# A change to a kernel

A Trainium2 kernel in raw Bass. Each change is traced through the code before it is run; then its result is given, and at the end why.

## The inputs

The reference program's inputs, by name, type and shape:

~~~text
x: float32 [64, 256, 256]
adj: int32 [64, 256, 256]
L0_gnn_W1: float32 [256, 256]
L0_gnn_a1: float32 [512, 1]
L0_gnn_W2: float32 [256, 256]
L0_gnn_a2: float32 [512, 1]
L0_gnn_w_ff1: float32 [256, 1024]
L0_gnn_b_ff1: float32 [1024]
L0_gnn_w_ff2: float32 [1024, 256]
L0_gnn_b_ff2: float32 [256]
L0_gnn_g_ln1: float32 [256]
L0_gnn_b_ln1: float32 [256]
L0_gnn_g_ln2: float32 [256]
L0_gnn_b_ln2: float32 [256]
L1_gnn_Wq: float32 [256, 256]
L1_gnn_bq: float32 [256]
L1_gnn_Wk: float32 [256, 256]
L1_gnn_bk: float32 [256]
L1_gnn_Wv: float32 [4, 256, 256]
L1_gnn_bv: float32 [4, 256]
L1_gnn_Wo: float32 [256, 256]
L1_gnn_bo: float32 [256]
L1_gnn_W1: float32 [256, 1024]
L1_gnn_b1: float32 [1024]
L1_gnn_W2: float32 [1024, 256]
L1_gnn_b2: float32 [256]
L1_gnn_g1: float32 [256]
L1_gnn_beta1: float32 [256]
L1_gnn_g2: float32 [256]
L1_gnn_beta2: float32 [256]
~~~

## The kernel

This version passes the check below. Parts that the changes do not touch are left out, as marked.

~~~python
import concourse.bass as bass
from concourse import mybir
from contextlib import ExitStack
class Event:
    def __init__(self, sem, per_graph):
        self.sem, self.per_graph = sem, per_graph
    def __call__(self, g, n):
        return self.sem, g * self.per_graph + n
def adj_seq_kernel(nc: bass.Bass, x, xT, adjT, p0, p1, out):
    f32, f32r, i32 = mybir.dt.float32, mybir.dt.float32r, mybir.dt.int32
    ALU, ACT, AX = mybir.AluOpType, mybir.ActivationFunctionType, mybir.AxisListType
    B, N, D = x.shape
    P = 128
    C = D // P
    assert N == D == C * P
    U = p0["w_ff1"].shape[1]
    UC = U // P
    R = p1["Wv"].shape[0]
    RA = 2
    XR = R - RA + 1
    H = 8
    DH = D // H
    HG = P // DH
    SCALE = 1.0 / float(DH) ** 0.5
    ALPHA, NEG, EPS = 0.2, -9000000000000000.0, 1e-5
    WE = D + 2
    ctx = ExitStack()
    with ctx:
        def sb(name, shape, dt=f32, c=ctx):
            return c.enter_context(nc.sbuf_tensor(name, shape, dt))
        def pair(name, shape, c=ctx):
            return sb(name + "_hi", shape, f32r, c), sb(name + "_lo", shape, f32r, c)
        def staged_pair(name, full_name, shape):
            hi, first = sb(name + "_hi", shape, f32r), ExitStack()
            full = sb(full_name, shape, f32, first)
            first.close()
            return (hi, sb(name + "_lo", shape, f32r)), full
        def ps(name, shape):
            return ctx.enter_context(nc.psum_tensor(name, shape, f32))
        def event(name, per_graph):
            return Event(ctx.enter_context(nc.semaphore(name)), per_graph)
        def value(t):
            return (t if isinstance(t, bass.AP) else t[:]).bitcast(f32)
        gat_w = [pair(f"gat_w{l}", [P, C, WE]) for l in range(2)]
        up_w = [pair(f"up_w{l}", [P, C, U]) for l in range(2)]
        down_w = [pair(f"down_w{l}", [P, UC, D]) for l in range(2)]
        q_w, k_w, o_w = pair("q_w", [P, C, D]), pair("k_w", [P, C, D]), sb("o_w", [P, C, D])
        v_w = pair("v_w", [P, C, R * D])
# ... lines 49 to 52 left out
        shift_col = [sb(f"shift_col{n}", [P, C]) for n in range(3)]
        up_bias = [sb(f"up_bias{l}", [P, UC]) for l in range(2)]
        qk_bias = sb("qk_bias", [P, 2, C])
        ident = sb("ident", [P, P])
# ... lines 57 to 61 left out
        raw_up = [sb(f"raw_up{l}", [P, C, U], c=raw_ctx) for l in range(2)]
        raw_down = [sb(f"raw_down{l}", [P, UC, D], c=raw_ctx) for l in range(2)]
        raw_qk = [sb(f"raw_{n}", [P, C, D], c=raw_ctx) for n in "qk"]
        raw_v = sb("raw_v", [P, C, R * D], c=raw_ctx)
        raw_next = [sb(f"raw_next{n}", [P, D], c=raw_ctx) for n in range(3)]
        raw_ctx.close()
        prob = [sb(f"prob{hg}", [P, HG, C, N]) for hg in range(2)]
        masked = sb("masked", [P, 2, HG, C * N])
        hid, hid_full = staged_pair("hid", "hid_full", [P, UC, N])
        v_sb = sb("v_sb", [P, C, R * D])
        ao, rec_rows, rec_wide = sb("ao", [P, C, N]), sb("rec_rows", [P, C, N]), sb("rec_wide", [P, 2, C, P])
# ... lines 73 to 91 left out
        more_flag = sb("more_flag", [1, 1], i32)
        s_least = sb("s_least", [P, 2 * HG * C])
        s_sum, s_rec = sb("s_sum", [P, 2 * HG * C]), sb("s_rec", [P, 2 * HG * C])
        ps_g = ps("ps_g", [P, 2, 512])
        ps_f = ps("ps_f", [P, 1, 512])
        ps_ao = ps("ps_ao", [P, 1, 512])
        ps1 = ps("ps1", [P, 4, 512])
        prep_a = event("prep_a", 0)
        prep_v = event("prep_v", 0)
# ... lines 101 to 117 left out
        h1_hi, h1_lo = event("h1_hi", 1), event("h1_lo", 1)
        ysum = [event(f"ysum{n}", 1) for n in range(4)]
        stat_set = [event(f"stat_set{n}", 2) for n in range(4)]
        mv_set = [event(f"mv_set{n}", 2) for n in range(4)]
# ... lines 122 to 127 left out
        hT_lo = [event(f"hT_lo{n}", 1) for n in range(3)]
        up_done = [event(f"up_done{l}", UC // 2) for l in range(2)]
        hid_set = [event(f"hid_set{l}", UC) for l in range(2)]
        hid_hi = [event(f"hid_hi{l}", UC // 2) for l in range(2)]
        hid_lo = [event(f"hid_lo{l}", UC // 2) for l in range(2)]
        down_done = [event(f"down_done{l}", 1) for l in range(2)]
        adj_top_set, adj_reaches_set = event("adj_top_set", 1), event("adj_reaches_set", 1)
# ... lines 135 to 140 left out
        s_least_set = event("s_least_set", 4)
        prob_set = event("prob_set", 4 * HG)
        s_rec_set, rec_wide_set = event("s_rec_set", 4), event("rec_wide_set", 2)
        prob_turned = event("prob_turned", 2 * HG)
        probT_set = event("probT_set", 2 * HG)
        masked_set, masked_more_set = event("masked_set", 4), event("masked_more_set", 4 * XR)
        outside_set = event("outside_set", 4)
# ... lines 148 to 151 left out
        def sp_features(sp, g):
            if not isinstance(g, int) or g > 0:
                sp.wait_ge(*wh_done(g - 1, 4))
            sp.dma_start(xT_in[:], xT[g].rearrange("(k p) n -> p k n", p=P)).then_inc(xT_loaded.sem, 16)
        def sp_edges0(sp, g):
            if not isinstance(g, int) or g > 0:
                sp.wait_ge(*g_least_set(g - 1, 4))
            sp.dma_start(adj0_in[:], adjT[g].rearrange("(k p) n -> p k n", p=P)).then_inc(adj0_loaded.sem, 16)
        def sp_nodes(sp, g):
            if not isinstance(g, int) or g > 0:
                sp.wait_ge(*turned[0](g - 1, 1))
                sp.wait_ge(*res_set[0](g - 1, 1))
            sp.dma_start(norm[0][:], x[g].rearrange("(k p) n -> p k n", p=P)).then_inc(x_loaded.sem, 16)
        def sp_edges1(sp, g):
            if not isinstance(g, int) or g > 0:
                sp.wait_ge(*masked_set(g - 1, 4))
                sp.wait_ge(*masked_more_set(g - 1, 4 * XR))
            sp.dma_start(adj1_in[:], adjT[g].rearrange("(k p) n -> p k n", p=P)).then_inc(adj1_loaded.sem, 16)
        def sp_store(sp, g):
            sp.wait_ge(*res_set[3](g, 2))
            sp.dma_start(out[g].rearrange("(k p) n -> p k n", p=P), norm[3][:]).then_inc(stored.sem, 16)
        def sp_body(sp, t, gat, att1, ff1):
            if gat:
                sp_features(sp, t + 3)
                sp_edges0(sp, t + 3)
                sp_nodes(sp, t + 3)
            if att1:
                sp_edges1(sp, t + 1)
            if ff1:
                sp_store(sp, t - 1)
        def product(ps_out, left, right, first, last):
            nc.tensor.matmul(ps_out, left[0], right[0], start=first, stop=False)
            nc.tensor.matmul(ps_out, left[0], right[1], start=False, stop=False)
            return nc.tensor.matmul(ps_out, left[1], right[0], start=False, stop=last)
        more = {}
        def cut(halves, *index):
            return tuple(h[(slice(None), *index)] for h in halves)
        def nodes(c):
            return slice(c * P, (c + 1) * P)
        WH1 = slice(WE, WE + P)
        def pe_gat_rows(pe, g, l):
            if l == 0:
                pe.wait_ge(*x_hi(g, 1))
                pe.wait_ge(*x_lo(g, 1))
                if not isinstance(g, int) or g > 0:
                    pe.wait_ge(*hT_lo[0](g - 1, 1))
            else:
                pe.wait_ge(*h1_hi(g, 1))
                pe.wait_ge(*h1_lo(g, 1))
            for k in range(C):
                last = product(ps_g[:, 0, 0:WE], cut(gT, k, nodes(0)), cut(gat_w[l], k), k == 0, k == C - 1)
            last.then_inc(wh_done.sem, 1)
        def pe_gat_cols(pe, g, l):
            for k in range(C):
                last = product(ps_g[:, 1, 0:WE], cut(gT, k, nodes(1)), cut(gat_w[l], k), k == 0, k == C - 1)
            last.then_inc(wh_done.sem, 1)
        def pe_gat_wh1(pe, g, l):
            pe.wait_ge(*wh12_set(g, l + 1))
            for i in range(C):
                last = nc.tensor.transpose(ps_g[:, i, WH1], wh12[:, i, 1:2].broadcast_to([P, P]), ident[:])
            last.then_inc(wh1_done.sem, 1)
        def pe_gat_mix(pe, g, l):
            pe.wait_ge(*wh_lo(g, l + 1))
            pe.wait_ge(*att_lo(g, 2 * l + 2))
            left, right = (wh, att_s) if l == 0 else (att_s, wh)
            for i in range(C):
                for k in range(C):
                    last = product(ps_g[:, 0, i * 256:(i + 1) * 256], cut(left, k, nodes(i)), cut(right, k),
                                   k == 0, k == C - 1)
            last.then_inc(mix_done.sem, 1)
        turn_bank = [ps_g[:, 1, :], ps_f[:, 0, :], ps_ao[:, 0, :]]
        def pe_turn(pe, g, n):
            pe.wait_ge(*norm_set[n](g, 2))
            for i in range(C):
                for f in range(C):
                    last = nc.tensor.transpose(turn_bank[n][:, f * N + i * P:f * N + (i + 1) * P],
                                               norm[n][:, i, nodes(f)], ident[:])
            last.then_inc(turned[n].sem, 1)
        ff_in = [0, 2]
        def pe_up(pe, g, l, m):
            if m == 0:
                pe.wait_ge(*hT_hi[ff_in[l]](g, 1))
                pe.wait_ge(*hT_lo[ff_in[l]](g, 1))
                if l == 1 and (not isinstance(g, int) or g < B - 2):
                    pe.wait_ge(*hT_lo[1](g + 2, 1))
                elif l == 1 and g > 0:
                    pe.wait_ge(*ysum[3](g - 1, 1))
                if l == 0 and (not isinstance(g, int) or g > 2):
                    pe.wait_ge(*ysum[3](g - 3, 1))
            else:
                pe.wait_ge(*hid_set[l](g, 2 * m))
            for u in range(2):
                for k in range(C):
                    last = product(ps_f[:, 0, u * N:(u + 1) * N], cut(up_w[l], k, nodes(2 * m + u)),
                                   cut(hT[ff_in[l]], k), k == 0, k == C - 1)
            last.then_inc(up_done[l].sem, 1)
        def pe_down(pe, g, l, i, half):
            if i == 0 and half == 0:
                pe.wait_ge(*hid_set[l](g, UC))
            for k in range(half * UC // 2, (half + 1) * UC // 2):
                if i == 0 and k % 2 == 0:
                    pe.wait_ge(*hid_lo[l](g, k // 2 + 1))
                last = product(ps_f[:, 0, i * D:(i + 1) * D], cut(hid, k, nodes(i)), cut(down_w[l], k),
                               k == 0, k == UC - 1)
            if i == C - 1 and half == 1:
                last.then_inc(down_done[l].sem, 1)
        def pe_qk(pe, g):
            pe.wait_ge(*hT_hi[1](g, 1))
            pe.wait_ge(*hT_lo[1](g, 1))
            if not isinstance(g, int) or g > 0:
                pe.wait_ge(*probT_set(g - 1, HG + 2))
            for b, w in enumerate((q_w, k_w)):
                for c in range(C):
                    for k in range(C):
                        last = product(ps1[:, b, c * N:(c + 1) * N], cut(w, k, nodes(c)), cut(hT[1], k),
                                       k == 0, k == C - 1)
                last.then_inc(qk_done.sem, 1)
        V_PARTS = [(0, 0), (1, 0), (0, 1), (1, 1)]
        def v_product(g, n):
            j, rr = V_PARTS[n]
            for k in range(C):
                last = product(ps_ao[:, 0, :], cut(hT[1], k, nodes(j)), cut(v_w, k, slice(rr * 512, rr * 512 + 512)),
                               k == 0, k == C - 1)
            return last
        def pe_reach(pe, g):
            pe.wait_ge(*adj_reaches_set(g, 1))
            if not isinstance(g, int) or g > 0:
                pe.wait_ge(*hT_lo[2](g - 1, 1))
            nc.tensor.matmul(ps_ao[0:1, 0, 0:1], adj_reaches[:], adj_reaches[:], start=True,
                             stop=True).then_inc(reach_counted.sem, 1)
        def pe_v(pe, g, n):
            if n == 0:
                pe.wait_ge(*flag_set(g, 1))
            if n:
                pe.wait_ge(*v_set(g, n))
            v_product(g, n).then_inc(v_done.sem, 1)
        def pe_flag(pe, g):
            pe.wait_ge(*flag_set(g, 1))
            pe.sem_inc(gate_t.sem, 1)
            more["pe"] = pe.value_load(more_flag[0:1, 0:1])
        def pe_v_more(pe, g):
            with pe.If(more["pe"] > 0):
                for n in range(2):
                    pe.wait_ge(*(v_more_set(g, 1) if n else v_set(g, 2)))
                    v_product(g, 2 + n).then_inc(v_more_done.sem, 1)
            with pe.Else():
                pe.sem_inc(v_more_done.sem, 2)
        def pe_scores(pe, g, hg):
            if hg == 0:
                pe.wait_ge(*qk_set(g, 4))
                if not isinstance(g, int) or g > 0:
                    pe.wait_ge(*probT_set(g - 1, 2 * HG))
            else:
                pe.wait_ge(*probT_set(g, HG))
            for i in range(C):
                for h in range(HG):
                    rows = slice(h * DH, (h + 1) * DH)
                    last = nc.tensor.matmul(ps1[:, h, i * N:(i + 1) * N], qk[rows, 0, hg, nodes(i)],
                                            qk[rows, 1, hg, :], start=True, stop=True)
            last.then_inc(s_done.sem, 1)
        def pe_prob_turn(pe, g, hg, m):
            for h in (2 * m, 2 * m + 1):
                if h % 2 == 0:
                    pe.wait_ge(*prob_set(g, C * (hg * HG + h + 2)))
                for i in range(C):
                    for j in range(C):
                        last = nc.tensor.transpose(ps1[:, h, j * N + i * P:j * N + (i + 1) * P],
                                                   prob[hg][:, h, i, nodes(j)], ident[:])
                last.then_inc(prob_turned.sem, 1)
        def av_product(hg, r, weights, first, last):
            for j in range(C):
                for h in range(HG):
                    col = r * D + hg * P + h * DH
                    done = nc.tensor.matmul(ps_ao[h * DH:(h + 1) * DH, 0, hg * N:(hg + 1) * N],
                                            v_sb[:, j, col:col + DH], weights(h, j),
                                            start=(first and j == 0), stop=(last and j == C - 1),
                                            skip_group_check=True)
            return done
        def masked_keys(hg):
            return lambda h, j: masked[:, hg, h, j * N:(j + 1) * N]
        def pe_rec_rows(pe, g, hg):
            pe.wait_ge(*rec_wide_set(g, hg + 1))
            for i in range(C):
                nc.tensor.transpose(ps_ao[:, 0, (1 - hg) * N + i * P:(1 - hg) * N + (i + 1) * P],
                                    rec_wide[:, hg, i, :], ident[:])
        def pe_av_all(pe, g, hg):
            if hg == 0:
                pe.wait_ge(*v_set(g, 2))
                pe.wait_ge(*v_more_set(g, 2))
            else:
                pe.wait_ge(*ao_set(g, 1))
            pe_rec_rows(pe, g, hg)
            pe.wait_ge(*probT_set(g, (hg + 1) * HG))
            av_product(hg, 0, lambda h, j: prob[hg][:, h, j, :], True, False).then_inc(av_done.sem, 1)
        def pe_av_one(pe, g, hg):
            pe.wait_ge(*masked_set(g, 2 * hg + 2))
            av_product(hg, 1, masked_keys(hg), False, True).then_inc(av_done.sem, 1)
        def pe_av_more(pe, g, hg):
            with pe.If(more["pe"] > 0):
                for e in range(XR):
                    pe.wait_ge(*masked_more_set(g, 2 * (hg * XR + e) + 2))
                    av_product(hg, RA + e if e < XR - 1 else 0, masked_keys(hg), False,
                               e == XR - 1).then_inc(av_more_done.sem, 1)
            with pe.Else():
                pe.sem_inc(av_more_done.sem, XR)
        def pe_wo(pe, g):
            pe.wait_ge(*ao_set(g, 2))
            for i in range(C):
                for k in range(C):
                    last = nc.tensor.matmul(ps_ao[:, 0, i * D:(i + 1) * D], ao[:, k, nodes(i)], o_w[:, k, :],
                                            start=(k == 0), stop=(k == C - 1))
            last.then_inc(wo_done.sem, 1)
        def pe_body(pe, t, gat, ff0, att1, ff1):
            a, b, c, d = t + 1, t, t + 2, t - 1
            if att1:
                pe_qk(pe, b)
            if ff0:
                pe_up(pe, a, 0, 0)
            if att1:
                pe_scores(pe, b, 0)
            if ff0:
                pe_up(pe, a, 0, 1)
            if gat:
                pe_gat_rows(pe, c, 0)
            if ff1:
                pe_wo(pe, d)
            if ff0:
                pe_up(pe, a, 0, 2)
            if gat:
                pe_gat_cols(pe, c, 0)
                pe_gat_wh1(pe, c, 0)
            if att1:
                pe_prob_turn(pe, b, 0, 0)
            if ff0:
                pe_up(pe, a, 0, 3)
            if att1:
                pe_prob_turn(pe, b, 0, 1)
                pe_scores(pe, b, 1)
            if ff0:
                pe_down(pe, a, 0, 0, 0)
            if ff0:
                pe_down(pe, a, 0, 0, 1)
            if ff1:
                pe_turn(pe, d, 2)
            if gat:
                pe_gat_mix(pe, c, 0)
            if ff0:
                pe_down(pe, a, 0, 1, 0)
                pe_down(pe, a, 0, 1, 1)
            if att1:
                pe_reach(pe, b)
            if gat:
                pe_gat_rows(pe, c, 1)
                pe_gat_cols(pe, c, 1)
                if isinstance(t, int) and t == -2:
                    pe_setup(pe)
                pe_gat_wh1(pe, c, 1)
            if att1:
                pe_v(pe, b, 0)
                pe_flag(pe, b)
                pe_prob_turn(pe, b, 1, 0)
                pe_v(pe, b, 1)
                pe_v_more(pe, b)
            if ff0:
                pe_turn(pe, a, 1)
            if att1:
                pe_prob_turn(pe, b, 1, 1)
                pe_av_all(pe, b, 0)
            if ff1:
                pe_up(pe, d, 1, 0)
            if att1:
                pe_av_one(pe, b, 0)
                pe_av_more(pe, b, 0)
            if ff1:
                pe_up(pe, d, 1, 1)
            if gat:
                pe_gat_mix(pe, c, 1)
            if ff1:
                pe_up(pe, d, 1, 2)
            if att1:
                pe_av_all(pe, b, 1)
            if ff1:
                pe_up(pe, d, 1, 3)
            if att1:
                pe_av_one(pe, b, 1)
            if ff1:
                pe_down(pe, d, 1, 0, 0)
            if att1:
                pe_av_more(pe, b, 1)
            if ff1:
                pe_down(pe, d, 1, 0, 1)
                pe_down(pe, d, 1, 1, 0)
            if gat:
                pe_turn(pe, c, 0)
            if ff1:
                pe_down(pe, d, 1, 1, 1)
        def act_gat_pre(act, g, l):
            act.wait_ge(*wh1_done(g, l + 1))
            for j in range(C):
                act.activation(score[:, j, :].rearrange("p (i n) -> p i n", n=P), ps_g[:, :, WH1], ACT.Identity,
                               bias=wh12[:, j, 0:1]).then_inc(pre_set.sem, 1)
        def act_gat_wh(act, g, l):
            act.wait_ge(*wh1_done(g, l + 1))
            act.activation(wh[0][:], ps_g[:, :, 0:D], ACT.Copy).then_inc(wh_hi.sem, 1)
        def act_gat_exp(act, g, l):
            act.wait_ge(*g_least_set(g, 2 * l + 2))
            for j in range(C):
                act.activation(score[:, j, :], score[:, j, :], ACT.Exp, bias=g_least[:, j:j + 1], scale=-1.0,
                               accum_out=g_sum[:, j:j + 1]).then_inc(att_set.sem, 1)
        def act_h1(act, g):
            act.wait_ge(*mix_done(g, 1))
            act.activation(gT[0][:].rearrange("p c n -> p (c n)"), ps_g[:, 0, :], ACT.Copy).then_inc(h1_hi.sem, 1)
        def act_turned(act, g, n):
            act.wait_ge(*turned[n](g, 1))
            act.activation(hT[n][0][:].rearrange("p c n -> p (c n)"), turn_bank[n], ACT.Copy).then_inc(hT_hi[n].sem, 1)
        def act_hidden(act, g, l, m):
            act.wait_ge(*up_done[l](g, m + 1))
            for u in range(2):
                act.activation(hid_full[:, 2 * m + u, :], ps_f[:, 0, u * N:(u + 1) * N],
                               ACT.Relu if l == 0 else ACT.Gelu,
                               bias=up_bias[l][:, 2 * m + u:2 * m + u + 1]).then_inc(hid_set[l].sem, 1)
            act.wait_ge(*hid_set[l](g, 2 * m + 2))
            act.activation(hid[0][:, 2 * m:2 * m + 2, :], hid_full[:, 2 * m:2 * m + 2, :], ACT.Copy).then_inc(hid_hi[l].sem, 1)
        def act_qk(act, g):
            for b in range(2):
                act.wait_ge(*qk_done(g, b + 1))
                for c in range(C):
                    act.activation(qk[:, b, c, :], ps1[:, b, c * N:(c + 1) * N], ACT.Identity,
                                   bias=qk_bias[:, b, c:c + 1]).then_inc(qk_set.sem, 1)
        def act_prob(act, g, hg, m):
            for h in (2 * m, 2 * m + 1):
                if h % 2 == 0:
                    act.wait_ge(*s_least_set(g, 2 * hg + h // 2 + 1))
                for i in range(C):
                    col = (hg * HG + h) * C + i
                    act.activation(prob[hg][:, h, i, :], ps1[:, h, i * N:(i + 1) * N], ACT.Exp,
                                   bias=s_least[:, col:col + 1], scale=-1.0,
                                   accum_out=s_sum[:, col:col + 1]).then_inc(prob_set.sem, 1)
        def act_prob_turned(act, g, hg, m):
            for h in (2 * m, 2 * m + 1):
                act.wait_ge(*prob_turned(g, hg * HG + h + 1))
                act.activation(prob[hg][:, h, :, :].rearrange("p c n -> p (c n)"), ps1[:, h, :],
                               ACT.Copy).then_inc(probT_set.sem, 1)
        def act_ao(act, g, hg):
            act.wait_ge(*av_done(g, 2 * hg + 2))
            act.wait_ge(*av_more_done(g, (hg + 1) * XR))
            act.activation(rec_rows[:, hg, :], ps_ao[:, 0, (1 - hg) * N:(2 - hg) * N],
                           ACT.Copy).then_inc(rec_rows_set.sem, 1)
        def act_body(act, t, gat, ff0, att1, ff1):
            a, b, c, d = t + 1, t, t + 2, t - 1
            if att1:
                act_qk(act, b)
            if ff0:
                act_hidden(act, a, 0, 0)
            if att1:
                act_prob(act, b, 0, 0)
            if ff0:
                act_hidden(act, a, 0, 1)
            if att1:
                act_prob(act, b, 0, 1)
            if ff0:
                act_hidden(act, a, 0, 2)
            if att1:
                act_prob_turned(act, b, 0, 0)
            if gat:
# ... lines 517 to 526 left out
            if gat:
                act_h1(act, c)
                if isinstance(t, int) and t == -2:
                    act_setup(act)
            if ff1:
                act_turned(act, d, 2)
            if att1:
# ... lines 534 to 541 left out
            if ff0:
                act_turned(act, a, 1)
            if ff1:
                act_hidden(act, d, 1, 0)
            if att1:
                act_ao(act, b, 0)
                act_prob_turned(act, b, 1, 1)
            if ff1:
                act_hidden(act, d, 1, 1)
                act_hidden(act, d, 1, 2)
# ... lines 552 to 556 left out
        def dve_gat_in(dve, g):
            dve.wait_ge(*xT_loaded(g, 16))
            dve.tensor_copy(gT[0][:], xT_in[:]).then_inc(x_hi.sem, 1)
        def dve_fence(dve, g):
            dve.wait_ge(*adj0_loaded(g, 16))
            dve.tensor_scalar(fence, adj0_in[:], 0.0, -NEG, ALU.is_le, ALU.mult).then_inc(fence_set.sem, 1)
        def dve_gat_wh12(dve, g, l):
            dve.wait_ge(*wh_done(g, 2 * l + 2))
            dve.tensor_copy(wh12[:], ps_g[:, :, D:WE]).then_inc(wh12_set.sem, 1)
        def dve_gat_wh(dve, g, l):
            dve.wait_ge(*wh_hi(g, l + 1))
            dve.wait_ge(*pre_set(g, 2 * l + 2))
            dve.tensor_tensor(wh[1][:], ps_g[:, :, 0:D], value(wh[0][:]), ALU.subtract).then_inc(wh_lo.sem, 1)
        def dve_gat_score(dve, g, l):
            dve.wait_ge(*pre_set(g, 2 * l + 2))
            dve.scalar_tensor_tensor(out=score[:], in0=score[:], scalar=ALPHA, in1=score[:],
                                     op0=ALU.mult, op1=ALU.min).then_inc(score_set.sem, 1)
            dve.wait_ge(*score_set(g, l + 1))
            if l == 0:
                dve.wait_ge(*fence_set(g, 1))
            dve.sem_inc(gate_v.sem, 1)
            for j in range(C):
                dve.tensor_tensor_reduce(out=score[:, j, :], in0=score[:, j, :], in1=fence[:, j, :], scale=1.0,
                                         scalar=3.0e38, op0=ALU.add, op1=ALU.min,
                                         accum_out=g_least[:, j:j + 1]).then_inc(g_least_set.sem, 1)
        def dve_gat_split(dve, g, l):
            dve.wait_ge(*att_set(g, 2 * l + 2))
            dve.reciprocal(g_rec[:], g_sum[:]).then_inc(g_rec_set.sem, 1)
            dve.wait_ge(*g_rec_set(g, l + 1))
            for j in range(C):
                dve.tensor_scalar(att_s[0][:, j, :], score[:, j, :], g_rec[:, j:j + 1], None,
                                  ALU.mult).then_inc(att_hi.sem, 1)
            dve.wait_ge(*att_hi(g, 2 * l + 2))
            for j in range(C):
                dve.scalar_tensor_tensor(out=att_s[1][:, j, :], in0=score[:, j, :], scalar=g_rec[:, j:j + 1],
                                         in1=value(att_s[0][:, j, :]), op0=ALU.mult,
                                         op1=ALU.subtract).then_inc(att_lo.sem, 1)
        def dve_h1(dve, g):
            dve.wait_ge(*h1_hi(g, 1))
            dve.tensor_tensor(gT[1][:].rearrange("p c n -> p (c n)"), ps_g[:, 0, :],
                              value(gT[0][:]).rearrange("p c n -> p (c n)"), ALU.subtract).then_inc(h1_lo.sem, 1)
        ln_bank = [ps_g[:, 0, :], ps_f[:, 0, :], ps_ao[:, 0, :], ps_f[:, 0, :]]
        ln_done = [lambda g: mix_done(g, 2), lambda g: down_done[0](g, 1), lambda g: wo_done(g, 1),
                   lambda g: down_done[1](g, 1)]
        def dve_norm(dve, g, n):
            dve.wait_ge(*ln_done[n](g))
            dve.wait_ge(*(x_loaded(g, 16) if n == 0 else res_set[n - 1](g, 2)))
            if n == 1 and (not isinstance(g, int) or g > 0):
                dve.wait_ge(*res_set[1](g - 1, 1))
            if n == 3 and (not isinstance(g, int) or g > 0):
                dve.wait_ge(*stored(g - 1, 16))
            residual = norm[0] if n == 0 else res[n - 1]
            y = norm[n]
            dve.tensor_tensor(y[:].rearrange("p c n -> p (c n)"), ln_bank[n],
                              residual[:].rearrange("p c n -> p (c n)"), ALU.add).then_inc(ysum[n].sem, 1)
            dve.wait_ge(*ysum[n](g, 1))
            for i in range(C):
                dve.bn_stats(stats[n][:, i, :], y[:, i, :]).then_inc(stat_set[n].sem, 1)
            dve.wait_ge(*stat_set[n](g, 2))
            dve.sem_inc(gate_v.sem, 1)
            for i in range(C):
                dve.bn_aggr(meanvar[n][:, i, :], stats[n][:, i, :]).then_inc(mv_set[n].sem, 1)
            dve.wait_ge(*mv_set[n](g, 2))
            dve.tensor_scalar(vareps[n][:].unsqueeze(2), meanvar[n][:, :, 1:2], EPS, None, ALU.add).then_inc(ve_set[n].sem, 1)
        def dve_norm_end(dve, g, n):
            dve.wait_ge(*rstd_set[n](g, 1))
            for i in range(C):
                dve.tensor_scalar(norm[n][:, i, :], norm[n][:, i, :], meanvar[n][:, i, 0:1], rstd[n][:, i:i + 1],
                                  ALU.subtract, ALU.mult).then_inc(norm_set[n].sem, 1)
        def dve_turned(dve, g, n):
            dve.wait_ge(*hT_hi[n](g, 1))
            dve.tensor_tensor(hT[n][1][:].rearrange("p c n -> p (c n)"), turn_bank[n],
                              value(hT[n][0][:]).rearrange("p c n -> p (c n)"), ALU.subtract).then_inc(hT_lo[n].sem, 1)
        def dve_adj_top(dve, g):
            dve.wait_ge(*adj1_loaded(g, 16))
            edges = adj1_in[:].rearrange("p c n -> p (c n)")
            dve.scalar_tensor_tensor(out=masked[:, 1, 0, :], in0=edges, scalar=1.0, in1=edges, op0=ALU.subtract,
                                     op1=ALU.mult, accum_out=adj_top[:]).then_inc(adj_top_set.sem, 1)
            dve.wait_ge(*adj_top_set(g, 1))
            dve.tensor_scalar(adj_reaches[:], adj_top[:], 1.0, None, ALU.is_ge).then_inc(adj_reaches_set.sem, 1)
        def dve_reach(dve, g):
            dve.wait_ge(*reach_counted(g, 1))
            dve.tensor_copy(more_flag[:], ps_ao[0:1, 0, 0:1]).then_inc(flag_set.sem, 1)
        def dve_flag(dve, g):
            dve.wait_ge(*flag_set(g, 1))
            dve.sem_inc(gate_v.sem, 1)
            more["dve"] = dve.value_load(more_flag[0:1, 0:1])
        def v_out(n):
            j, rr = V_PARTS[n]
            return nc.vector.tensor_tensor(v_sb[:, j, rr * 512:(rr + 1) * 512], ps_ao[:, 0, :],
                                           v_bias[:, rr * 512:(rr + 1) * 512], ALU.add)
        def dve_v(dve, g, n):
            dve.wait_ge(*v_done(g, n + 1))
            v_out(n).then_inc(v_set.sem, 1)
        def dve_v_more(dve, g):
            with dve.If(more["dve"] > 0):
                for n in range(2):
                    dve.wait_ge(*v_more_done(g, n + 1))
                    v_out(2 + n).then_inc(v_more_set.sem, 1)
            with dve.Else():
                dve.sem_inc(v_more_set.sem, 2)
        def dve_least(dve, g, hg, m):
            cols = slice((hg * HG + 2 * m) * C, (hg * HG + 2 * m + 2) * C)
            dve.wait_ge(*s_done(g, hg + 1))
            dve.tensor_reduce(s_least[:, cols], ps1[:, 2 * m:2 * m + 2, :].rearrange("p b (c n) -> p (b c) n", n=N),
                              AX.X, ALU.min).then_inc(s_least_set.sem, 1)
        def dve_rec(dve, g, hg, m):
            cols = slice((hg * HG + 2 * m) * C, (hg * HG + 2 * m + 2) * C)
            dve.wait_ge(*prob_set(g, C * (hg * HG + 2 * m + 2)))
            dve.reciprocal(s_rec[:, cols], s_sum[:, cols]).then_inc(s_rec_set.sem, 1)
        def mask_pair(hg, edges, scalar, op, m):
            return nc.vector.scalar_tensor_tensor(
                out=masked[:, hg, 2 * m:2 * m + 2, :],
                in0=edges.unsqueeze(1).broadcast_to([P, 2, C * N]), scalar=scalar,
                in1=prob[hg][:, 2 * m:2 * m + 2, :, :].rearrange("p h c n -> p h (c n)"),
                op0=op, op1=ALU.mult)
        def dve_mask(dve, g, hg):
            if hg == 0:
                dve.wait_ge(*adj1_loaded(g, 16))
            for m in range(2):
                dve.wait_ge(*probT_set(g, hg * HG + 2 * m + 2))
                mask_pair(hg, adj1_in[:].rearrange("p c n -> p (c n)"), 1.0, ALU.is_equal, m).then_inc(masked_set.sem, 1)
        def dve_mask_more(dve, g, hg):
            with dve.If(more["dve"] > 0):
                edges, outside = adj1_in[:].rearrange("p c n -> p (c n)"), masked[:, 1 - hg, 0, :]
                dve.tensor_scalar(outside, edges, 0.0, -1.0, ALU.is_lt, ALU.mult).then_inc(outside_set.sem, 1)
                dve.wait_ge(*outside_set(g, 2 * hg + 1))
                dve.scalar_tensor_tensor(out=outside, in0=edges, scalar=float(R - 1), in1=outside,
                                         op0=ALU.is_gt, op1=ALU.subtract).then_inc(outside_set.sem, 1)
                dve.wait_ge(*outside_set(g, 2 * hg + 2))
                for e in range(XR):
                    dve.wait_ge(*(av_more_done(g, hg * XR + e) if e else av_done(g, 2 * hg + 2)))
                    for m in range(2):
                        if e < XR - 1:
                            done = mask_pair(hg, edges, float(RA + e), ALU.is_equal, m)
                        else:
                            done = mask_pair(hg, outside, -1.0, ALU.mult, m)
                        done.then_inc(masked_more_set.sem, 1)
            with dve.Else():
                dve.sem_inc(outside_set.sem, 2)
                dve.sem_inc(masked_more_set.sem, 2 * XR)
        def dve_ao(dve, g, hg):
            dve.wait_ge(*rec_rows_set(g, hg + 1))
            dve.tensor_tensor(ao[:, hg, :], ps_ao[:, 0, hg * N:(hg + 1) * N], rec_rows[:, hg, :],
                              ALU.mult).then_inc(ao_set.sem, 1)
        def dve_body(dve, t, gat, ff0, att1, ff1):
            a, b, c, d = t + 1, t, t + 2, t - 1
            if gat:
                dve_fence(dve, c)
                dve_gat_in(dve, c)
            if att1:
                dve_least(dve, b, 0, 0)
                dve_least(dve, b, 0, 1)
                dve_adj_top(dve, b)
                dve_rec(dve, b, 0, 0)
                dve_rec(dve, b, 0, 1)
            if ff1:
                dve_norm(dve, d, 2)
            if gat:
                dve_gat_wh12(dve, c, 0)
                dve_gat_wh(dve, c, 0)
            if ff1:
                dve_norm_end(dve, d, 2)
            if gat:
                dve_gat_score(dve, c, 0)
            if att1:
                dve_least(dve, b, 1, 0)
            if gat:
                dve_gat_split(dve, c, 0)
            if att1:
                dve_mask(dve, b, 0)
                dve_rec(dve, b, 1, 0)
            if ff1:
                dve_turned(dve, d, 2)
            if gat:
                dve_h1(dve, c)
                if isinstance(t, int) and t == -2:
                    dve_setup(dve)
            if att1:
                dve_least(dve, b, 1, 1)
            if ff0:
                dve_norm(dve, a, 1)
            if att1:
                dve_rec(dve, b, 1, 1)
                dve_reach(dve, b)
            if gat:
                dve_gat_wh12(dve, c, 1)
                dve_gat_wh(dve, c, 1)
            if ff0:
                dve_norm_end(dve, a, 1)
            if att1:
                dve_v(dve, b, 0)
            if gat:
                dve_gat_score(dve, c, 1)
            if att1:
                dve_v(dve, b, 1)
                dve_flag(dve, b)
                dve_v_more(dve, b)
            if gat:
                dve_gat_split(dve, c, 1)
            if ff0:
                dve_turned(dve, a, 1)
            if att1:
                dve_mask_more(dve, b, 0)
                dve_ao(dve, b, 0)
                dve_mask(dve, b, 1)
            if gat:
                dve_norm(dve, c, 0)
            if att1:
                dve_mask_more(dve, b, 1)
            if gat:
                dve_norm_end(dve, c, 0)
            if ff1:
                dve_norm(dve, d, 3)
            if att1:
                dve_ao(dve, b, 1)
            if ff1:
                dve_norm_end(dve, d, 3)
            if gat:
                dve_turned(dve, c, 0)
        def pool_gat_in(pool, g):
            pool.wait_ge(*x_hi(g, 1))
            pool.tensor_tensor(gT[1][:], xT_in[:], value(gT[0][:]), ALU.subtract).then_inc(x_lo.sem, 1)
        def pool_rstd(pool, g, n):
            pool.wait_ge(*ve_set[n](g, 1))
            pool.tensor_tensor(rstd[n][:], vareps[n][:], neg_half[:], ALU.pow).then_inc(rstd_set[n].sem, 1)
        def pool_affine(pool, g, n):
            pool.wait_ge(*norm_set[n](g, 2))
            if n == 2:
                pool.wait_ge(*turned[n](g, 1))
            if n in (0, 1) and (not isinstance(g, int) or g > 0):
                pool.wait_ge(*ysum[n + 1](g - 1, 1))
            pool.tensor_tensor(res[n][:], norm[n][:], gain_row[n][:].unsqueeze(1).broadcast_to([P, C, D]),
                               ALU.mult).then_inc(res_set[n].sem, 1)
            pool.wait_ge(*res_set[n](g, 1))
            pool.tensor_tensor(res[n][:], res[n][:], shift_row[n][:].unsqueeze(1).broadcast_to([P, C, D]),
                               ALU.add).then_inc(res_set[n].sem, 1)
        def pool_hidden(pool, g, l, m):
            pool.wait_ge(*hid_hi[l](g, m + 1))
            pool.tensor_tensor(hid[1][:, 2 * m:2 * m + 2, :], hid_full[:, 2 * m:2 * m + 2, :],
                               value(hid[0][:, 2 * m:2 * m + 2, :]), ALU.subtract).then_inc(hid_lo[l].sem, 1)
        def pool_rec_wide(pool, g, hg):
            pool.wait_ge(*s_rec_set(g, 2 * hg + 2))
            if not isinstance(g, int) or g > 0:
                pool.wait_ge(*rec_rows_set(g - 1, hg + 1))
            pool.sem_inc(gate_p.sem, 1)
            cols = s_rec[:].rearrange("p (a h c) -> p a c h", a=2, h=HG)
            pool.tensor_copy(rec_wide[:, hg, :, :].rearrange("p c (h d) -> p c h d", d=DH),
                             cols[:, hg, :, :].unsqueeze(3).broadcast_to([P, C, HG, DH])).then_inc(rec_wide_set.sem, 1)
        def pool_body(pool, t, gat, ff0, att1, ff1):
            a, b, c, d = t + 1, t, t + 2, t - 1
            if gat:
                pool_gat_in(pool, c)
                if isinstance(t, int) and t == -2:
                    pool_setup(pool)
            if ff0:
                pool_hidden(pool, a, 0, 0)
            if ff1:
                pool_rstd(pool, d, 2)
            if ff0:
# ... lines 817 to 822 left out
            if ff0:
                pool_rstd(pool, a, 1)
            if ff1:
                pool_affine(pool, d, 2)
            if att1:
                pool_rec_wide(pool, b, 1)
            if ff1:
                pool_hidden(pool, d, 1, 0)
                pool_hidden(pool, d, 1, 1)
                pool_hidden(pool, d, 1, 2)
                pool_hidden(pool, d, 1, 3)
            if gat:
                pool_rstd(pool, c, 0)
                pool_affine(pool, c, 0)
            if ff1:
                pool_rstd(pool, d, 3)
                pool_affine(pool, d, 3)
        def rows(w):
            return w.rearrange("(k p) n -> p k n", p=P)
        def across(v):
            return v.unsqueeze(0).broadcast_to([P, v.shape[0]])
        def columns(tile, v):
            return tile, v.rearrange("(c p) -> p c", p=P)
# ... lines 846 to 865 left out
        params_in = [ctx.enter_context(nc.semaphore(f"params_in{n}")) for n in range(len(groups))]
        FIRST = 2
        splits = [[(raw_up[0], up_w[0])], [(raw_down[0], down_w[0])],
                  [(raw_qk[0], q_w), (raw_qk[1], k_w)], [(raw_v, v_w)],
                  [(raw_up[1], up_w[1])], [(raw_down[1], down_w[1])]]
        gain_of = [0, None, 1, 1, 2, None]
        POOL_SPLITS = (1, 5)
        gat_splits = [(raw_gat[l], gat_w[l]) for l in range(2)]
        TURNED_A = 2
        WA = TURNED_A + 8
        HI = WA + len(gat_splits)
        LO = HI + len(gat_splits)
        GAT_READY = LO + 3 + R - 1
        Q_TURNED = GAT_READY + 2
        V_DIFF = Q_TURNED + R - 1
        WIDE = V_DIFF + C
        BIASED = 5
        shift_wide = raw_prod[:, 0, 0, :, 0:P]
        PREP_V = WIDE + BIASED + C * sum(len(g) for n, g in enumerate(splits) if n not in POOL_SPLITS)
        PREP_P = 4 + len(POOL_SPLITS)
        V_GROUP = 3
        ahead = [sum(len(g) * (1 if gain_of[n] is None else C) for n, g in enumerate(splits[:m]))
                 for m in range(len(splits) + 1)]
        PREP_A = ahead[-1]
        def sp_setup(sp):
            for n, (group, there) in enumerate(zip(groups, params_in)):
                for dst, src in group:
                    sp.dma_start(dst, src, allow_slow_non_contiguous=True).then_inc(there, 16)
                if n == 0:
                    sp_features(sp, 0)
                    sp_edges0(sp, 0)
                    sp_nodes(sp, 0)
        def act_setup(act):
            for n, group in enumerate(splits):
# ... lines 900 to 904 left out
                for raw, (hi, _) in group:
                    if gain_of[n] is None:
                        act.activation(hi[:], raw[:], ACT.Copy).then_inc(prep_a.sem, 1)
                    else:
                        for k in range(C):
                            act.activation(hi[:, k, :], raw[:, k, :], ACT.Copy,
                                           scale=gain_col[gain_of[n]][:, k:k + 1]).then_inc(prep_a.sem, 1)
        def pe_setup(pe):
# ... lines 913 to 915 left out
            for l in range(2):
                for u in range(UC):
                    for k in range(C):
                        last = nc.tensor.matmul(ps_f[:, 0, l * UC + u:l * UC + u + 1], raw_up[l][:, k, nodes(u)],
                                                shift_col[ff_in[l]][:, k:k + 1], start=(k == 0), stop=(k == C - 1))
                last.then_inc(prep_t.sem, 1)
            pe.wait_ge(prep_v.sem, WIDE)
            for b in range(2):
                for c in range(C):
                    for k in range(C):
                        col = 2 * UC + b * C + c
                        last = nc.tensor.matmul(ps_f[:, 0, col:col + 1], raw_qk[b][:, k, nodes(c)],
                                                shift_col[1][:, k:k + 1], start=(k == 0), stop=(k == C - 1))
            last.then_inc(prep_t.sem, 1)
            for rr in range(R // 2):
                for k in range(C):
                    last = nc.tensor.matmul(ps1[:, rr, :], shift_wide[:, k, :], raw_v[:, k, rr * 512:(rr + 1) * 512],
                                            start=(k == 0), stop=(k == C - 1))
                last.then_inc(prep_t.sem, 1)
        def split_lo(eng, n, done):
            eng.wait_ge(prep_a.sem, ahead[n + 1])
            for raw, (hi, lo) in splits[n]:
                eng.tensor_tensor(lo[:], raw[:], value(hi), ALU.subtract).then_inc(done.sem, 1)
        def split_lo_scaled(dve, n):
            dve.wait_ge(prep_a.sem, ahead[n + 1])
            for raw, (hi, lo) in splits[n]:
                for k in range(C):
                    dve.scalar_tensor_tensor(out=lo[:, k, :], in0=raw[:, k, :], scalar=gain_col[gain_of[n]][:, k:k + 1],
                                             in1=value(hi[:, k, :]), op0=ALU.mult,
                                             op1=ALU.subtract).then_inc(prep_v.sem, 1)
# ... lines 946 to 969 left out
        def dve_setup(dve):
# ... lines 971 to 979 left out
            for n in range(len(splits)):
                if n not in POOL_SPLITS:
                    split_lo_scaled(dve, n)
            dve.wait_ge(prep_t.sem, BIASED)
            for l in range(2):
                dve.tensor_tensor(up_bias[l][:], up_bias[l][:], ps_f[:, 0, l * UC:(l + 1) * UC],
                                  ALU.add).then_inc(prep_v.sem, 1)
            dve.tensor_tensor(qk_bias[:].rearrange("p b c -> p (b c)"), qk_bias[:].rearrange("p b c -> p (b c)"),
                              ps_f[:, 0, 2 * UC:2 * UC + 2 * C], ALU.add).then_inc(prep_v.sem, 1)
            for rr in range(R // 2):
                dve.tensor_tensor(v_bias[:, rr * 512:(rr + 1) * 512], v_bias[:, rr * 512:(rr + 1) * 512],
                                  ps1[:, rr, :], ALU.add).then_inc(prep_v.sem, 1)
        def pool_gat_setup(pool):
            pool.memset(ident[:], 0.0).then_inc(prep_p.sem, 1)
            pool.memset(neg_half[:], -0.5).then_inc(prep_p.sem, 1)
            pool.wait_ge(prep_p.sem, 2)
            pool.affine_select(out=ident[:], in_=ident[:], compare_op=ALU.not_equal, fill=1.0, base=0,
                               pattern=[[-1, P]], channel_multiplier=1).then_inc(prep_p.sem, 2)
        def pool_setup(pool):
            for n in POOL_SPLITS:
                split_lo(pool, n, prep_p)
        def gat_ready(eng):
            eng.wait_ge(prep_v.sem, GAT_READY)
            eng.wait_ge(prep_p.sem, 4)
            eng.wait_ge(params_in[1], 16 * len(groups[1]))
        def ready(eng):
            eng.wait_ge(prep_a.sem, PREP_A)
            eng.wait_ge(prep_v.sem, PREP_V)
            eng.wait_ge(prep_p.sem, PREP_P)
        def run(eng, body):
            gat_ready(eng)
            body(eng, -2, True, False, False, False)
            ready(eng)
            body(eng, -1, True, True, False, False)
            body(eng, 0, True, True, True, False)
            body(eng, 1, True, True, True, True)
            with eng.Fori(2, B - 2) as t:
                body(eng, t, True, True, True, True)
            body(eng, B - 2, False, True, True, True)
            body(eng, B - 1, False, False, True, True)
            body(eng, B, False, False, False, True)
        def sp_run(sp):
            sp_edges1(sp, 0)
            sp_body(sp, -2, True, False, False)
            sp_body(sp, -1, True, False, False)
            sp_body(sp, 0, True, True, False)
            with sp.Fori(1, B - 3) as t:
                sp_body(sp, t, True, True, True)
            sp_body(sp, B - 3, False, True, True)
            sp_body(sp, B - 2, False, True, True)
            sp_body(sp, B - 1, False, False, True)
            sp_body(sp, B, False, False, True)
        block = ctx.enter_context(nc.Block())
        @block.sync
        def _(sp):
            sp_setup(sp)
            sp_run(sp)
            sp.wait_ge(*stored(B - 1, 16))
        @block.tensor
        def _(pe):
            run(pe, pe_body)
        @block.scalar
        def _(act):
            run(act, act_body)
        @block.vector
        def _(dve):
            dve_gat_setup(dve)
            run(dve, dve_body)
        @block.gpsimd
        def _(pool):
            pool_gat_setup(pool)
            run(pool, pool_body)
_L0 = ["W1", "a1", "W2", "a2", "w_ff1", "b_ff1", "w_ff2", "b_ff2", "g_ln1", "b_ln1", "g_ln2", "b_ln2"]
_L1 = ["Wq", "bq", "Wk", "bk", "Wv", "bv", "Wo", "bo", "W1", "b1", "W2", "b2", "g1", "beta1", "g2", "beta2"]
def kernel(**inputs):
# ... lines 1055 to 1059 left out
    def given(name, a):
        a = np.ascontiguousarray(a)
        arrays[name] = a
        return nc.dram_tensor(name, a.shape, mybir.dt.from_np(a.dtype), kind="ExternalInput").ap()
# ... lines 1064 to 1069 left out
    out = nc.dram_tensor("out_nodes", xs.shape, mybir.dt.float32, kind="ExternalOutput").ap()
# ... lines 1071 to 1074 left out
~~~

## The check

Each version is built for the chip and then run in the instruction-level simulator with its race detector on. The run must end, and the outputs must be finite and agree with the reference within bounds. A version can fail by a data race, a semaphore race, a deadlock, NaN or inf, wrong values, a read of memory that it has not written, or a refusal by the build. The simulator fills memory that was never written with NaN and refuses most reads of bytes that still belong to an earlier tile.

## Change 1, to the kernel above

~~~diff
--- before.py
+++ after.py
@@ -222,32 +222,41 @@
         turn_bank = [ps_g[:, 1, :], ps_f[:, 0, :], ps_ao[:, 0, :]]
         def pe_turn(pe, g, n):
             pe.wait_ge(*norm_set[n](g, 2))
+            if n == 2 and (not isinstance(g, int) or g < B - 2):
+                pe.wait_ge(*hid_set[0](g + 2, UC))
             for i in range(C):
                 for f in range(C):
                     last = nc.tensor.transpose(turn_bank[n][:, f * N + i * P:f * N + (i + 1) * P],
                                                norm[n][:, i, nodes(f)], ident[:])
             last.then_inc(turned[n].sem, 1)
         ff_in = [0, 2]
+        up_bank = [[ps_f[:, 0, :], ps_ao[:, 0, :], ps_f[:, 0, :], ps_ao[:, 0, :]],
+                   [ps1[:, 0, :], ps1[:, 1, :], ps_f[:, 0, :], ps1[:, 0, :]]]
         def pe_up(pe, g, l, m):
             if m == 0:
                 pe.wait_ge(*hT_hi[ff_in[l]](g, 1))
                 pe.wait_ge(*hT_lo[ff_in[l]](g, 1))
-                if l == 1 and (not isinstance(g, int) or g < B - 2):
+            if l == 0 and m == 0 and (not isinstance(g, int) or g > 2):
+                pe.wait_ge(*ysum[3](g - 3, 1))
+            if l == 0 and m == 1 and (not isinstance(g, int) or g > 1):
+                pe.wait_ge(*ysum[2](g - 2, 1))
+            if l == 1 and m == 0 and (not isinstance(g, int) or g < B - 1):
+                pe.wait_ge(*probT_set(g + 1, HG + 2))
+            if l == 1 and m == 2:
+                if not isinstance(g, int) or g < B - 2:
                     pe.wait_ge(*hT_lo[1](g + 2, 1))
-                elif l == 1 and g > 0:
+                elif g > 0:
                     pe.wait_ge(*ysum[3](g - 1, 1))
-                if l == 0 and (not isinstance(g, int) or g > 2):
-                    pe.wait_ge(*ysum[3](g - 3, 1))
-            else:
-                pe.wait_ge(*hid_set[l](g, 2 * m))
+            if l == 0 and m >= 2 or l == 1 and m == 3:
+                pe.wait_ge(*hid_set[l](g, 2 * m - 2 if l == 0 else 2))
             for u in range(2):
                 for k in range(C):
-                    last = product(ps_f[:, 0, u * N:(u + 1) * N], cut(up_w[l], k, nodes(2 * m + u)),
+                    last = product(up_bank[l][m][:, u * N:(u + 1) * N], cut(up_w[l], k, nodes(2 * m + u)),
                                    cut(hT[ff_in[l]], k), k == 0, k == C - 1)
             last.then_inc(up_done[l].sem, 1)
         def pe_down(pe, g, l, i, half):
             if i == 0 and half == 0:
-                pe.wait_ge(*hid_set[l](g, UC))
+                pe.wait_ge(*hid_set[l](g, UC - 2))
             for k in range(half * UC // 2, (half + 1) * UC // 2):
                 if i == 0 and k % 2 == 0:
                     pe.wait_ge(*hid_lo[l](g, k // 2 + 1))
@@ -260,6 +269,8 @@
             pe.wait_ge(*hT_lo[1](g, 1))
             if not isinstance(g, int) or g > 0:
                 pe.wait_ge(*probT_set(g - 1, HG + 2))
+            if not isinstance(g, int) or g > 1:
+                pe.wait_ge(*hid_set[1](g - 2, UC))
             for b, w in enumerate((q_w, k_w)):
                 for c in range(C):
                     for k in range(C):
@@ -277,6 +288,8 @@
             pe.wait_ge(*adj_reaches_set(g, 1))
             if not isinstance(g, int) or g > 0:
                 pe.wait_ge(*hT_lo[2](g - 1, 1))
+            if not isinstance(g, int) or g < B - 1:
+                pe.wait_ge(*hid_set[0](g + 1, UC))
             nc.tensor.matmul(ps_ao[0:1, 0, 0:1], adj_reaches[:], adj_reaches[:], start=True,
                              stop=True).then_inc(reach_counted.sem, 1)
         def pe_v(pe, g, n):
@@ -367,14 +380,14 @@
                 pe_qk(pe, b)
             if ff0:
                 pe_up(pe, a, 0, 0)
+            if ff1:
+                pe_wo(pe, d)
             if att1:
                 pe_scores(pe, b, 0)
             if ff0:
                 pe_up(pe, a, 0, 1)
             if gat:
                 pe_gat_rows(pe, c, 0)
-            if ff1:
-                pe_wo(pe, d)
             if ff0:
                 pe_up(pe, a, 0, 2)
             if gat:
@@ -467,7 +480,7 @@
         def act_hidden(act, g, l, m):
             act.wait_ge(*up_done[l](g, m + 1))
             for u in range(2):
-                act.activation(hid_full[:, 2 * m + u, :], ps_f[:, 0, u * N:(u + 1) * N],
+                act.activation(hid_full[:, 2 * m + u, :], up_bank[l][m][:, u * N:(u + 1) * N],
                                ACT.Relu if l == 0 else ACT.Gelu,
                                bias=up_bias[l][:, 2 * m + u:2 * m + u + 1]).then_inc(hid_set[l].sem, 1)
             act.wait_ge(*hid_set[l](g, 2 * m + 2))
~~~

### Trace

1. Hunks in order.
 - `pe_turn`: for n == 2, a new wait on `hid_set[0](g + 2, UC)` before the writes to ps_ao.
 - `up_bank`: feed-forward 0 puts m = 0..3 in ps_f, ps_ao, ps_f, ps_ao; feed-forward 1 puts them in ps1 bank 0, ps1 bank 1, ps_f, ps1 bank 0.
 - `pe_up`: the waits are rearranged. New ones are on `ysum[2](g - 2, 1)`, `probT_set(g + 1, HG + 2)` and lower counts of `hid_set`.
 - `pe_down`: the opening wait falls from UC to UC - 2.
 - `pe_qk`: new wait on `hid_set[1](g - 2, UC)`.
 - `pe_reach`: new wait on `hid_set[0](g + 1, UC)`.
 - `pe_body`: `pe_wo(d)` moves from after `pe_gat_rows(c, 0)` to just before `pe_scores(b, 0)`.
 - `act_hidden`: reads `up_bank[l][m]`.

2. Constants. The shape [64, 256, 256] of x gives D = N = 256 and C = 2. H = 8 gives DH = 32 and HG = 4. Four calls of `pe_up` with two units each give UC = 8. In trip t: a = t+1, b = t, c = t+2, d = t-1.

3. `pe_turn`, n == 2, g = d. Index g + 2 is t+1 = a, and count 8 means that all hidden parts of a have left ps_f and ps_ao. The guard `g < B - 2` drops the wait at t = B-1, where ff0 is False. `pe_down(a, 0, 0, 1)` has already waited for `hid_lo[0](a, 4)`, which depends on hid_set 8 through `act.wait_ge(*hid_set[l](g, 2 * m + 2))` and hid_hi. This wait therefore adds no new dependency.

4. `up_bank` for l = 0. Is ps_f free at m = 2? The wait is `hid_set[0](g, 2*2 - 2)` = 2, which is the reader of m = 0. At m = 3 it is 4, which covers the reader of m = 1 in ps_ao. Both match. Each output half is 256 fp32 columns, so a product stays inside one 2 KiB bank, and the two halves run their groups one after the other. ScalarE may read all of these PSUM banks.

5. `pe_down` at UC - 2 = 6. The last reader of ps_f is m = 2 in both layers, which raises hid_set to 6. For l = 0, m = 3 is in ps_ao, and for l = 1 it is in ps1 bank 0. The data of k = 6 and 7 are still guarded by `hid_lo[l](g, 4)`. This closes.

6. Feed-forward 1. At m = 0 the bank ps1[0] last held head 0 of hg 1 of graph b = d+1, and m = 1 uses head 1's bank. `probT_set(g + 1, HG + 2)` = 6 counts four copies of hg 0 plus heads 0 and 1 of hg 1, so both banks have been read. m = 3 waits for `hid_set[1](g, 2)`, the reader of m = 0. m = 2 on ps_f waits for `hT_lo[1](g + 2, 1)`, the last reader of the turned graph a. The next `pe_qk`, for graph t+1, waits for `hid_set[1](t - 1, 8)`, which is the same d. No gap appears here.

7. ps_ao at `pe_up(a, 0, 1)`. `pe_wo(d)` now precedes it, and wo's result is read by `dve_norm(d, 2)` through `ln_bank[2]`. The added wait is `pe.wait_ge(*ysum[2](g - 2, 1))` with g = a, so a - 2 = d. It names the right consumer, so there is no overwrite. The question becomes whether that consumer can run before this point.

8. Start with earlier trips. At t = -1, a = 0 and at t = 0, a = 1: the guard `g > 1` is false, so nothing is awaited. ps_ao at t = 0 was last read by `act_hidden(0, 0, 3)`, already covered by `hid_lo[0](0, 4)` in `pe_down`. `pe_reach(0)` waits for `hid_set[0](1, 8)` and is ordered after those reads. These trips go through on the printed lines.

9. Trip t = 1: a = 2, b = 1, c = 3, d = 0. PE issues `pe_qk(1)`, `pe_up(2, 0, 0)`, `pe_wo(0)`, `pe_scores(1, 0)`, then `pe_up(2, 0, 1)`. Here `g > 1` holds, so PE stops at `ysum[2](0, 1)`, value 1. The only increment of ysum[2] is in `dve_norm(dve, g, 2)`, first reached for d = 0 in this trip, so the semaphore is 0.

10. VectorE in trip 1, in its program order: `dve_fence(3)`, `dve_gat_in(3)`, `dve_least(1, 0, 0)`, `dve_least(1, 0, 1)`, `dve_adj_top(1)`, `dve_rec(1, 0, 0)`, `dve_rec(1, 0, 1)`, and only then `dve_norm(0, 2)`. The least values need `s_done(1, 1)`, which `pe_scores(1, 0)` gives. `dve_rec(1, 0, 0)` needs prob_set at C*2 = 4 into graph 1. `dve_rec(1, 0, 1)` executes `dve.wait_ge(*prob_set(g, C * (hg * HG + 2 * m + 2)))` = 2*(0 + 2 + 2) = 8 into graph 1, absolute value 16 + 8 = 24.

11. Who brings prob_set to 8 into the graph? `act_prob(1, 0, 0)` handles heads 0 and 1, four increments. `act_prob(1, 0, 1)` handles heads 2 and 3, the other four. ScalarE's printed order is `act_qk(1)`, `act_hidden(2, 0, 0)`, `act_prob(1, 0, 0)`, `act_hidden(2, 0, 1)`, `act_prob(1, 0, 1)`. The omitted part of act_body begins later, after `act_prob_turned(b, 0, 0)`.

12. `act_hidden(2, 0, 1)` begins with `act.wait_ge(*up_done[l](g, m + 1))` = `up_done[0](2, 2)`. That second increment for graph 2 comes only from the last matmul of `pe_up(2, 0, 1)`, the call at which PE stands. The circle is:
 - PE at `pe_up(2, 0, 1)` waits for ysum[2](0), from `dve_norm(0, 2)`.
 - VectorE at `dve_rec(1, 0, 1)` waits for prob_set 8, from `act_prob(1, 0, 1)`.
 - ScalarE at `act_hidden(2, 0, 1)` waits for up_done 2, from `pe_up(2, 0, 1)`.

13. Could another path open it? Each engine has its own instruction stream, and a blocked wait holds what follows in that stream; the semaphores have no other writers. GpSimd adds to none of the three. Before the change `pe_up(a, 0, 1)` waited only for `hid_set[0](a, 2)`, supplied by `act_hidden(a, 0, 0)`, so the circle is new. It does not depend on data or timing, and `body(eng, 1, True, True, True, True)` is always executed.

14. `pe_wo(0)` in its new place waits for `ao_set(0, 2)`, raised by `dve_ao(0, 1)` at the end of trip 0, so the move alone does no harm. `pe_reach`'s added wait, index b + 1 = a, is already implied by `pe_down`'s hid_lo 4.

15. Weighing. The new bank uses are guarded by matching counts, and no race was found in the trips before t = 1. The three-engine circle of steps 9 to 12 arises on every schedule in trip 1. The forecast is a hang there, with PE, VectorE and ScalarE each waiting on the next. Parts of the bodies are left out, but the three orders that form the circle are all printed.

Verdict before the run: it deadlocks (chance of passing: 2 in 100).

### Result

The version deadlocked.

~~~text
DeadlockException: Deadlock detected!
simulate(): machine quiescent with 46 timeline(s) still parked — deadlock:
  core 0 I-3209: parked on SemWait { wait: SyncWait { sync_type: semaphore, id: 164, ant_name: Some("up_done0"), wait_mode: sem_ge_imm, wait_value: Some(10), wait_reg: None }, receive_overhead_ns: 8 }
  core 0 I-4095: parked on SemWait { wait: SyncWait { sync_type: semaphore, id: 188, ant_name: Some("prob_set"), wait_mode: sem_ge_imm, wait_value: Some(24), wait_reg: None }, receive_overhead_ns: 7 }
  core 0 I-4956: parked on SemWait { wait: SyncWait { sync_type: semaphore, id: 141, ant_name: Some("ve_set2"), wait_mode: sem_ge_imm, wait_value: Some(1), wait_reg: None }, receive_overhead_ns: 35 }
[cut]
~~~

## Why change 1 failed

Another version passed the same check. Against the failing version:

~~~diff
--- before.py
+++ after.py
@@ -717,14 +717,14 @@
             if gat:
                 dve_fence(dve, c)
                 dve_gat_in(dve, c)
+            if ff1:
+                dve_norm(dve, d, 2)
             if att1:
                 dve_least(dve, b, 0, 0)
                 dve_least(dve, b, 0, 1)
                 dve_adj_top(dve, b)
                 dve_rec(dve, b, 0, 0)
                 dve_rec(dve, b, 0, 1)
-            if ff1:
-                dve_norm(dve, d, 2)
             if gat:
                 dve_gat_wh12(dve, c, 0)
                 dve_gat_wh(dve, c, 0)
~~~

The rule comes from the code: a wait can only be met if its increment can be reached without anything that the waiting engine issues after that wait.

In trip t = 1, `pe_up(2, 0, 1)` runs the new `pe.wait_ge(*ysum[2](g - 2, 1))`, value 1. Its increment is in `dve_norm(0, 2)`, which VectorE issues after `dve_rec(1, 0, 1)`. That call waits for prob_set 1·16 + 8 = 24, the parked value of I-4095. The last four of those increments come from `act_prob(1, 0, 1)`, behind `act_hidden(2, 0, 1)`. This one waits for up_done0 at 2·4 + 2 = 10, the value of I-3209, which only the blocked `pe_up(2, 0, 1)` raises. I-4956 on ve_set2 at 1 is likely `pool_rstd(0, 2)`, a consequence. The printed part of the message does not show the PE wait; that link is read from the code, and the repair below bears it out.

The earlier kernel had VectorE in the same order, but there `pe_up(a, 0, 1)` waited only for `hid_set[0](a, 2)`.

The repair moves `dve_norm(dve, d, 2)` ahead of `dve_least` and `dve_rec`. PE has already issued `pe_wo(0)`, so ysum[2] rises without the scores. It cures the circle and keeps the wait. A chip would hang too: each engine follows its own stream, and the semaphores have no other source.

The trace in hindsight. The forecast was right. Steps 9 to 12 decided it, by following the new ysum[2] wait through VectorE and ScalarE back to PE. Recounted, prob_set is 1·16 + 8 = 24, and the up_done count of 2 into graph 2 is absolute 2·4 + 2 = 10. Both equal the values in the message.

Step 11 places the left-out part of act_body after the calls that matter, so the circle rests on printed orders. The result confirms the VectorE and ScalarE waits. It does not test the bank guards of steps 4 to 6 in later trips; the passing version leaves those lines as they are and passed. The trace named no second fault.

To carry over. When a buffer moves to a bank that another stage uses and a wait for that stage's reader is added, follow the awaited increment backwards through every engine's program order, in the first trip where the guard holds, and check that nothing ahead of it needs the blocked engine.
